# A change to a kernel

A Trainium2 kernel in raw Bass. Each change is traced through the code before it is run; then its result is given, and at the end why.

## The inputs

The reference program's inputs, by name, type and shape:

~~~text
L0_attn_x: float32 [32, 512, 256]
L0_attn_Wq: float32 [256, 256]
L0_attn_bq: float32 [256]
L0_attn_Wk: float32 [256, 256]
L0_attn_bk: float32 [256]
L0_attn_Wv: float32 [256, 256]
L0_attn_bv: float32 [256]
L0_attn_Wo: float32 [256, 256]
L0_attn_bo: float32 [256]
L0_ffn_ln_gamma: float32 [256]
L0_ffn_ln_beta: float32 [256]
L0_ffn_fc1_q: int32 [256, 1024]
L0_ffn_fc1_scales: float32 [2, 1024]
L0_ffn_fc1_bias: float32 [1024]
L0_ffn_fc2_q: int32 [1024, 256]
L0_ffn_fc2_scales: float32 [8, 256]
L0_ffn_fc2_bias: float32 [256]
~~~

## The kernel

This version passes the check below. Parts that the changes do not touch are left out, as marked.

~~~python
from contextlib import ExitStack
import concourse.bass as bass
from concourse import mybir
import numpy as np
F32 = mybir.dt.float32
F32R = mybir.dt.float32r
I32 = mybir.dt.int32
ALU = mybir.AluOpType
ACT = mybir.ActivationFunctionType
P = 128
EPS = 1e-5
class Event:
    def __init__(self, sem, per, step=1, early=0):
        self.sem, self.per, self.step, self.early = sem, per, step, early
    def done(self, instruction):
        return instruction.then_inc(self.sem, self.step)
    def value(self, batch, k):
        return (batch + self.early) * (self.per * self.step) + (k + 1) * self.step
class Waiter:
    def __init__(self, engine, i):
        self.engine, self.i, self.known = engine, i, {}
    def alone(self, event, shift=0, k=None):
        self.need(event, shift, k)
        self.engine.sem_inc(self.idle, 1)
    def need(self, event, shift=0, k=None):
        k = event.per - 1 if k is None else k
        if self.known.get((id(event), shift), -1) >= k:
            return
        self.known[(id(event), shift)] = k
        value = event.value(self.i + shift, k)
        if not isinstance(value, int) or value > 0:
            self.engine.wait_ge(event.sem, value)
def build(nc, x, wq_t, bq, wk_t, bk, wv_t, bv, wo_t, bo, gamma, beta, q1, sc1, b1, q2, sc2, b2, out):
    B, S, D = x.shape
    F = q1.shape[1]
    HEADS = 16
    HD = D // HEADS
    C = S // P
    T = D // P
    HT = HEADS // T
    FT = F // P
    HALF = P // 2
    U = C * T
# ... lines 44 to 47 left out
    SLOTS = 4
# ... lines 49 to 51 left out
    with ExitStack() as ctx:
        def sb(name, shape, dtype=F32):
            return ctx.enter_context(nc.sbuf_tensor(name, shape, dtype))
        def bank(name):
            return ctx.enter_context(nc.psum_tensor(name, [P, 512], F32))
        def sem(name):
# ... lines 58 to 60 left out
        w1_q = sb("w1_q", [P, T, F], F32R)
        w2_hi, w2_lo = sb("w2_hi", [P, FT, D], F32R), sb("w2_lo", [P, FT, D], F32R)
# ... lines 63 to 66 left out
        ones = sb("ones", [P, 1])
        table_warm = sb("table_warm", [P, 1])
# ... lines 69 to 72 left out
        scale_1 = sb("scale_1", [P, T, FT])
        bias_1 = sb("bias_1", [P, FT])
        beta_w1 = sb("beta_w1", [P, T, FT])
        bias_1in = sb("bias_1in", [P, FT])
        gamma_c, beta_c, bv_c = sb("gamma_c", [P, T]), sb("beta_c", [P, T]), sb("bv_c", [P, T])
# ... lines 78 to 81 left out
        x_hat = sb("x_hat", [P, C, D])
# ... lines 83 to 85 left out
        qk = sb("qk", [P, T, S])
        rden_tok = sb("rden_tok", [P, T, C, HT])
        k_stack, q_stack = sb("k_stack", [ROWS, T, PAIRS, S], F32R), sb("q_stack", [ROWS, T, PAIRS, 2, S], F32R)
        k_tok = sb("k_tok", [P, C, D])
        v_pad = sb("v_pad", [P, C, HT * T // 2, 4, HD])
        probs = [sb(f"probs{n}", [P, HT, P]) for n in range(2)]
        state = sb("state", [P, 3, P])
        gt_hi, gt_lo = sb("gt_hi", [P, T, S], F32R), sb("gt_lo", [P, T, S], F32R)
        x1 = sb("x1", [P, C, D])
        hn2 = x_hat
        res = sb("res", [P, C, D])
        silu_f = sb("silu_f", [P, SLOTS, S])
        k_hi, k_lo = (silu_f[:, n * T:(n + 1) * T, :] for n in range(2))
        q_hi, q_lo = (tile_[:, :, :].rearrange("p h q -> p (h q)").rearrange("p (t s) -> p t s", t=T) for tile_ in probs)
        s_hi, s_lo = sb("s_hi", [P, FT, S], F32R), sb("s_lo", [P, FT, S], F32R)
        stats1, stats2 = sb("stats1", [P, C, 6]), sb("stats2", [P, C, 6])
# ... lines 102 to 135 stand in the diff
            return BORROWED[use] if use in BORROWED else ring[RING[use]]
        def ev(name, per, **more):
            return Event(sem(name), per, **more)
# ... lines 139 to 143 left out
        xhat = ev("xhat", 1)
        e_xb = ev("e_xb", 1)
        xt_pe, xt_h, xt_l = ev("xt_pe", T), ev("xt_h", T), ev("xt_l", T)
        qk_pe, qk_exp, qk_clip, phi = ev("qk_pe", 2 * T), ev("qk_exp", 2 * T), ev("qk_clip", 2 * T), ev("phi", 2 * T)
        v_pe, v_sb = ev("v_pe", C // 2), ev("v_sb", C)
        kt_pe, kt_sb = ev("kt_pe", C // 2), ev("kt_sb", C // 2)
        kcum, qkcum = ev("kcum", T), ev("qkcum", T)
# ... lines 151 to 164 left out
        upd_pe, snap = ev("upd_pe", T * (C - 1)), ev("snap", T * (C - 1))
        av_pe = ev("av_pe", U)
        den_pe, rden, rspread, rb_pe, rb_sb = ev("den_pe", 1), ev("rden", 1), ev("rspread", 1), ev("rb_pe", T), ev("rb_sb", T)
# ... lines 168 to 178 stand in the diff
        silu, sh, sl = ev("silu", FT, **F_), ev("sh", FT, **F_), ev("sl", FT, **F_)
        z_pe, e_out = ev("z_pe", C // 2, **F_), ev("e_out", C // 2, **F_)
        store = ev("store", 2, step=16, **F_)
        Waiter.idle = sem("idle")
        p_const, p_bias, p_dma = sem("p_const"), sem("p_bias"), sem("p_dma")
        p_zero, p_late = sem("p_zero"), sem("p_late")
# ... lines 185 to 191 stand in the diff
        def batch_shift(use):
            return -1 if use in FFN_USES else 1 if use in NEXT_USES else 0
        def free_bank(w, use, present):
# ... lines 195 to 208 stand in the diff
                return
            n = USES.index(use)
            m = n - 1
            while m > n - 1 - len(USES):
                earlier = m < 0
                other = USES[m % len(USES)]
                shift = batch_shift(other) - earlier
                exists = other in present or (earlier and not (isinstance(w.i, int) and w.i + shift >= B))
                exists = exists and not (isinstance(w.i, int) and w.i + shift < 0)
                if RING[other] == RING[use] and exists:
                    event, k = LAST_READ[other]
                    w.need(event, shift, k)
                    return
                m -= 1
# ... lines 223 to 229 left out
        def pe_projection(e, w, n, m, s, present):
# ... lines 231 to 234 left out
            cols = slice(m * P, (m + 1) * P)
# ... lines 236 to 245 left out
        def pe_transposes(e, w, src, t, use, present, event, chunk_ready=None):
            free_bank(w, use, present)
            for c in range(C):
                if chunk_ready:
# ... lines 250 to 256 stand in the diff
                w.need(xhat, 1)
                for t in range(T):
                    pe_transposes(e, w, x_hat, t, f"xt{t}", present, xt_pe)
            def ffn_in():
                for t in range(T):
                    pe_transposes(e, w, hn2, t, f"ht{t}", present, ht_pe, lambda c: w.need(e_hn2, -1, c))
            def fc1(j):
                if not Fn:
                    return
# ... lines 266 to 275 stand in the diff
                w.need(sh, -1)
                w.need(sl, -1)
# ... lines 278 to 285 left out
            def fc2_group(j):
# ... lines 287 to 291 left out
                for c in range(C):
# ... lines 293 to 295 left out
                    e.matmul(z, s_hi[:, j, toks], w2_hi[:, j, :], start=(j == 0 and h == 0), stop=False,
                             skip_group_check=True)
                    e.matmul(z, s_hi[:, j, toks], w2_lo[:, j, :], start=False, stop=False, skip_group_check=True)
                    last = e.matmul(z, s_lo[:, j, toks], w2_hi[:, j, :], start=False, stop=(j == FT - 1),
                                    skip_group_check=True)
                    if j == FT - 1 and h:
                        z_pe.done(last)
            def k_transposes(n):
                w.need(phi, 0, 2)
                free_bank(w, f"kt{n}", present)
                for h in range(2):
                    for t in range(T):
                        c = 2 * n + h
                        last = e.transpose(ring_bank(f"kt{n}")[:, (h * T + t) * P:(h * T + t + 1) * P],
                                           phi_k[:, t, c * P:(c + 1) * P], ident[:, :])
# ... lines 311 to 323 stand in the diff
                        need_masked(w, u - 1, r)
                    for n in range(2):
                        pair = 2 * r + n
                        last = e.matmul(sc[r][:, 2 * n * P:2 * (n + 1) * P], k_stack[:, t, pair, toks],
                                        q_stack[:, t, pair, :, toks], start=True, stop=True)
                sc_pe.done(last)
# ... lines 330 to 336 left out
            def update_state(u):
                t, c = divmod(u, C)
                if c == C - 1:
                    return
# ... lines 341 to 352 stand in the diff
                    need_masked(w, u, r)
# ... lines 354 to 359 stand in the diff
                            num[t][32 * pair:32 * pair + 32, c * P:(c + 1) * P],
                            v_pad[:, c, t * HT // 2 + pair, 2 * odd:2 * odd + 2, :],
                            probs[u % 2][:, 2 * pair + odd, :],
# ... lines 363 to 370 stand in the diff
                                        start=(t == 0 and c == 0), stop=True, skip_group_check=True)
                den_pe.done(last)
# ... lines 373 to 379 left out
            def project_kq(m):
                if N:
                    w.need(xt_l, 1)
                    pe_projection(e, w, "k", m, 1, present)
                    pe_projection(e, w, "q", m, 1, present)
            def project_v(n):
                if A:
# ... lines 387 to 410 stand in the diff
                scores(1)
                update_state(1)
# ... lines 413 to 425 left out
            if preparation:
                preparation()
            project_kq(0)
            if A:
# ... lines 430 to 435 stand in the diff
                w.need(at_l)
                for n in range(2):
# ... lines 438 to 443 stand in the diff
            w.need(sc_pe, 0, u)
            if u >= 2:
# ... lines 446 to 448 left out
            masked[r].done(e.tensor_tensor(
                half_probs(u, r), sc[r][:, :].rearrange("p (h q) -> p h q", h=HV),
# ... lines 451 to 456 stand in the diff
            w.alone(ln1_st, s)
            for c in range(C):
                last = e.bn_aggr(mv1[:, c, :], stats1[:, c, :])
            ln1_mv.done(last)
            w.need(ln1_mv, s)
            ln1_ve.done(e.tensor_scalar(ve1[:, :], mv1[:, :, 1], EPS, None, ALU.add))
        def ve_x_hat(e, w, s, c):
            w.need(ln1_r, s)
            w.need(xt_pe, s - 1)
            last = e.tensor_scalar(x_hat[:, c, :], x_in[:, c, :], mv1[:, c, 0:1], rstd1[:, c:c + 1],
                                   ALU.subtract, ALU.mult)
            if c == C - 1:
                xhat.done(last)
# ... lines 470 to 476 stand in the diff
                w.need(qk_exp, s, n)
                w.need(av_pe, s - 1, m * C + C - 1)
# ... lines 479 to 497 left out
            def ffn_scaled(j):
                w.need(f_pe, -1, T * j)
                if j >= SLOTS:
# ... lines 501 to 507 stand in the diff
                    return
                if not A and j + 1 < FT:
                    ffn_scaled(j + 1)
# ... lines 511 to 517 stand in the diff
                    for t in range(T):
                        w.need(q_out[t], 0)
                for r in range(1 if u in POOL_MASKS else 2):
                    mask_half(e, w, u, r)
            def snapshot(u):
# ... lines 523 to 531 left out
                    w.need(av_pe, -1)
# ... lines 533 to 539 stand in the diff
                attn.done(e.tensor_tensor(qk[:, t, :], num[t][:, :], qk[:, t, :], ALU.mult))
            def final(n):
                w.need(z_pe, -1, n)
                w.need(e_res, -1)
                w.need(store, -2)
                cs = slice(2 * n, 2 * n + 2)
# ... lines 546 to 554 stand in the diff
                        out=gt_lo[:, t, :], in0=ring_bank(f"ht{t}")[:, :], scalar=gamma_c[:, t:t + 1],
                        in1=gt_hi[:, t, :].bitcast(F32), op0=ALU.mult, op1=ALU.subtract))
            if N:
                for c in range(C):
                    ve_x_hat(e, w, 1, c)
# ... lines 560 to 572 stand in the diff
                mask(1)
                snapshot(1)
            for u in range(2, U):
                if u < 7:
                    ffn_sum(u + 1)
                if A:
                    mask(u)
# ... lines 580 to 585 stand in the diff
            if A:
                ve_lo(e, w, qk[:, 0, :], gt_hi, gt_lo, 0, at_h, 0, at_l)
            if preparation[1]:
# ... lines 589 to 604 left out
            if Fn:
                final(0)
            if N:
# ... lines 608 to 613 stand in the diff
                    e_x1.done(e.tensor_tensor(x1[:, cs, :], ring_bank(f"wo{n}")[:, :].rearrange("p (c d) -> p c d", c=2),
                                              xb[:, cs, :], ALU.add))
                w.need(e_x1)
# ... lines 617 to 620 left out
                for c in range(C):
                    last = e.bn_aggr(mv2[:, c, :], stats2[:, c, :])
                ln2_mv.done(last)
# ... lines 624 to 640 stand in the diff
                event.done(e.activation(hi[:, t, :], ring_bank(use)[:, :], ACT.Copy))
            def ffn_scaled(j):
                if not (Fn and A):
# ... lines 644 to 649 left out
                f_a.done(e.activation(silu_f[:, j % SLOTS, :], ring_bank(f"f{j}a")[:, :], ACT.Identity,
                                      bias=bias_1[:, j:j + 1], scale=scale_1[:, 0, j:j + 1]))
            def ffn_silu(j):
                if not Fn:
                    return
                slot = silu_f[:, j % SLOTS, :]
# ... lines 656 to 668 left out
            def exponentials(t, s):
                for n in (2 * t, 2 * t + 1):
# ... lines 671 to 678 left out
                    qk_clip.done(e.activation(part, qk_bank(is_q, m)[:, :], ACT.Relu,
# ... lines 680 to 733 stand in the diff
                    w.need(rb_pe, 0, t)
                    rb_sb.done(e.activation(qk[:, t, :], ring_bank(f"rb{t}")[:, :], ACT.Copy))
# ... lines 736 to 752 left out
            def attention_hi(t):
                if A:
                    w.need(attn, 0, t)
                    w.need(f_pe, -1)
                    at_h.done(e.activation(gt_hi[:, t, :], qk[:, t, :], ACT.Copy))
# ... lines 758 to 763 stand in the diff
            if N:
# ... lines 765 to 771 left out
        def po_norm(e, w, s):
# ... lines 773 to 779 stand in the diff
                    return
# ... lines 781 to 788 stand in the diff
                if A and j in POOL_MASKS:
                    w.need(copied, 0, POOL_MASKS.index(j))
                    po_masked.done(e.tensor_tensor(half_probs(j, 1), half_probs(j, 1),
                                                   causal[:, None, :].to_broadcast([P, HV, P]), ALU.mult))
                if A and j == FT - 2:
                    w.need(x_again, 0)
                    e_xb.done(e.tensor_tensor(xb[:, :, :], xb[:, :, :], bias_o[:, None, :].to_broadcast([P, C, D]), ALU.add))
                ffn_lo(j)
            if Fn:
                w.need(res_m, -1)
                e_res.done(e.tensor_tensor(res[:, :, :], res[:, :, :], bias_2[:, None, :].to_broadcast([P, C, D]), ALU.add))
            if N:
                for t in range(T):
                    w.need(kcum, 1, t)
                    w.need(phi, 1, 2 * t + 1)
                    qkcum.done(e.tensor_tensor(qk[:, t, :], qk[:, t, :], phi_q[:, t, :], ALU.mult))
            if A:
                w.need(ln2_ve, 0)
# ... lines 807 to 812 stand in the diff
        def sp_load_again(e, w, s, batch):
            w.need(e_x1, s - 1)
            x_again.done(e.dma_start(xb[:, :, :], x_v[batch]))
        def sp_stack(e, w, t, s):
            w.need(e_kl, s, t)
            for n, part in enumerate((k_hi, k_lo)):
                e.dma_start(k_rows[t, n], part[:, t, :]).then_inc(k_out[t].sem, 16)
            w.need(e_ql, s, t)
            for n, part in enumerate((q_hi, q_lo)):
                e.dma_start(q_rows[t, n], part[:, t, :]).then_inc(q_out[t].sem, 16)
            w.need(k_out[t], s)
            for n, part in enumerate((0, 1, 0)):
                e.dma_start(k_stack[2 * HD * n:2 * HD * (n + 1), t, :, :].bitcast(F32),
                            k_rows[t, part].rearrange("(g r) n -> r g n", g=PAIRS)).then_inc(k_in[t].sem, 16)
            w.need(q_out[t], s)
            for n, part in enumerate((0, 0, 1)):
                for odd in range(2):
                    first = HD * (2 * n + odd)
                    e.dma_start(q_stack[first:first + HD, t, :, odd, :].bitcast(F32),
                                q_rows[t, part].rearrange("(g a r) n -> a r g n", g=PAIRS, a=2)[odd])\
                        .then_inc(q_in[t].sem, 16)
        def sp_iteration(e, i, A, Fn, N, N2, preparation=None):
# ... lines 835 to 848 left out
            if N:
                sp_load_again(e, w, 1, i + 1)
# ... lines 851 to 869 stand in the diff
        def per_feature(ap):
# ... lines 871 to 874 left out
        def _(e):
            e.dma_start(x_in[:, :, :], x_v[0]).then_inc(load.sem, 16)
            src = {"q": wq_t, "k": wk_t, "v": wv_t, "o": wo_t}
            for n in WORDER:
                e.dma_start(stage_of(n), src[n].rearrange("(t p) n -> p t n", p=P)).then_inc(p_wdma[n], 16)
# ... lines 880 to 893 stand in the diff
            sp_iteration(e, -1, False, False, True, True, lambda: e.wait_ge(p_v, V_W1))
# ... lines 895 to 900 stand in the diff
                sp_iteration(e, i, True, True, True, True)
            sp_iteration(e, B - 2, True, True, True, False)
            sp_iteration(e, B - 1, True, True, False, False)
            sp_iteration(e, B, False, True, False, False)
            e.wait_ge(store.sem, store.value(B - 1, 1))
        @block.scalar
        def _(e):
            with nc.allow_non_contiguous_dma("small bias vectors, a feature per partition"):
                for dst, src in ((bias_qk[:, 0, :], bq), (bias_qk[:, 1, :], bk)):
                    e.dma_start(dst, per_feature(src)).then_inc(p_bias, 16)
                for dst, src in ((bv_c[:, :], bv), (beta_c[:, :], beta), (gamma_c[:, :], gamma)):
                    e.dma_start(dst, per_feature(src)).then_inc(p_dma, 16)
            e.wait_ge(p_const, 5)
            e.activation(table_warm[:, 0:1], ones[:, 0:1], ACT.Exp)
# ... lines 915 to 928 stand in the diff
                e.memset(tile_[:], value).then_inc(p_const, 1)
            e.memset(ones[:, :], 1.0).then_inc(p_const, 1)
            e.memset(minus_half[:, :, :], -0.5).then_inc(p_const, 1)
            e.wait_ge(p_const, 6)
            n = 6
            def select(ap, compare, base, pattern, mult, fill):
                nonlocal n
                e.affine_select(out=ap, in_=ap, compare_op=compare, fill=fill, base=base, pattern=pattern,
                                channel_multiplier=mult).then_inc(p_const, 1)
                n += 1
                e.wait_ge(p_const, n)
# ... lines 940 to 943 left out
            select(head_one[:, :], ALU.is_ge, 0, [[-HD, HT]], 1, 0.0)
            select(head_one[:, :], ALU.is_ge, HD - 1, [[HD, HT]], -1, 0.0)
# ... lines 946 to 956 stand in the diff
            def weights_lo(names):
                for n in names:
                    e.wait_ge(p_split_a, WORDER.index(n) + 1)
                    e.tensor_tensor(w_lo[n][:, :, :], stage_of(n), w_hi[n][:, :, :].bitcast(F32), ALU.subtract)\
                        .then_inc(p_split_v, 1)
            def projections():
                weights_lo("kq")
                e.wait_ge(p_bias, 16 * 2)
# ... lines 965 to 989 stand in the diff
                e.tensor_tensor(bias_1[:, :], beta_w1[:, 0, :], bias_1in[:, :], ALU.add).then_inc(p_v, 1)
            def weights_2_lo():
                for n in range(2):
                    e.wait_ge(p_split_a, len(WORDER) + 1 + n)
# ... lines 994 to 1019 stand in the diff
           L0_ffn_fc2_q, L0_ffn_fc2_scales, L0_ffn_fc2_bias):
# ... lines 1021 to 1037 left out
~~~

## The check

Each version is built for the chip and then run in the instruction-level simulator with its race detector on. The run must end, and the outputs must be finite and agree with the reference within bounds. A version can fail by a data race, a semaphore race, a deadlock, NaN or inf, wrong values, a read of memory that it has not written, or a refusal by the build. The simulator fills memory that was never written with NaN and refuses most reads of bytes that still belong to an earlier tile.

## Change 1, to the kernel above

~~~diff
--- before.py
+++ after.py
@@ -102,34 +102,36 @@
         mv1, mv2 = sb("mv1", [P, C, 2]), sb("mv2", [P, C, 2])
         ve1, rstd1 = sb("ve1", [P, C]), sb("rstd1", [P, C])
         ln2_in, ln2_rstd = sb("ln2_in", [P, 2, C]), sb("ln2_rstd", [P, 2, C])
-        res_mul, res_add = sb("res_mul", [P, C]), sb("res_add", [P, C])
+        res_mul, res_add, hn2_add = (sb(n, [P, C]) for n in ("res_mul", "res_add", "hn2_add"))
         stage_qkvo = {n: t for n, t in zip("qkvo", (phi_q, phi_k, k_tok[:, 0:T, :], k_tok[:, T:2 * T, :]))}
         def flat(ap):
             return ap.rearrange("p a n -> p (a n)")
         def by_group(ap):
             return ap.rearrange("p (g n) -> p g n", n=D)
         w1_i = [flat(tile_[:, :, :]).bitcast(I32) for tile_ in (res, xb)]
-        w2_i = [by_group(v_pad[:, 2 * n:2 * n + 2, :, :, :].rearrange("p c r a x -> p (c r a x)")).bitcast(I32) for n in range(2)]
-        sc2_b = [x_hat, x1]
-        w2_f = [res, x1]
+        w2_i = [by_group(flat(silu_f[:, 2 * n:2 * n + 2, :])).bitcast(I32) for n in range(2)]
+        w2_f = sc2_b = [res, x1]
         k_rows, q_rows = (nc.dram_tensor(f"{n}_rows", [T, 2, P, S], F32, kind="Internal").ap() for n in "kq")
         num = [bank(f"num{t}") for t in range(T)]
         state_acc = bank("state_acc")
         sc = [bank(f"sc{r}") for r in range(2)]
         ring = [bank(f"ring{n}") for n in range(3)]
-        RING = {"v1": 1, "ht0": 2, "ht1": 1, "f1a": 0, "f1b": 2, "f2a": 1, "f2b": 0, "f3a": 2, "f3b": 1, "rb0": 0,
+        RING = {"ht0": 0, "v1": 2, "kt1": 1, "f1a": 0, "f1b": 2, "f2a": 1, "f2b": 0, "f3a": 2, "f3b": 1, "rb0": 0,
                 "f4a": 2, "f4b": 1, "f5a": 0, "f5b": 2, "rb1": 1, "f6a": 0, "f6b": 2, "f7a": 1, "f7b": 0,
-                "xt0": 2, "xt1": 1, "k0": 0, "q0": 1, "z0": 2, "wo0": 1, "z1": 0}
+                "xt0": 2, "xt1": 1, "k0": 0, "q0": 1, "z0": 0, "wo0": 2, "z1": 1}
         USES = list(RING)
         NEXT_USES = {"xt0", "xt1", "k0", "q0"}
-        BORROWED = {"v0": state_acc, "kt0": sc[0], "kt1": sc[1], "f0a": num[0], "f0b": num[1], "wo1": num[0]}
+        BORROWED = {"v0": state_acc, "kt0": state_acc, "ht1": num[0], "f0a": num[0], "f0b": num[1], "wo1": num[0]}
         FFN_USES = {"ht0", "ht1", "z0", "z1"} | {f"f{j}{ab}" for j in range(FT) for ab in "ab"}
         def qk_bank(is_q, m):
             return sc[is_q] if m else ring_bank("kq"[is_q] + "0")
-        DEN = slice(T * P, T * P + U * HT)
+        DEN = slice(0, U * HT)
         def den_acc(t, c):
-            n = T * P + (t * C + c) * HT
-            return state_acc[:, n:n + HT]
+            n = (t * C + c) * HT
+            return num[1][:, n:n + HT]
+        TAIL = ((num[0], num[1]), (state_acc, ring[0]), (ring[1], ring[2]))
+        def ffn_bank(j, t, A):
+            return ring_bank(f"f{j}{'ab'[t]}") if A else TAIL[j % 3][t]
         def z_bank(n, A):
             return ring_bank(f"z{n}") if A else sc[n]
         def ring_bank(use):
@@ -168,11 +170,11 @@
         attn, at_h, at_l = ev("attn", T), ev("at_h", T), ev("at_l", T)
         wo_pe, e_x1 = ev("wo_pe", C // 2), ev("e_x1", C // 2)
         ln2_st, ln2_mv, ln2_ve, ln2_r = ev("ln2_st", 1), ev("ln2_mv", 1), ev("ln2_ve", 1), ev("ln2_r", 1)
-        res_c = ev("res_c", 1)
+        res_c, ln2_b = ev("res_c", 1), ev("ln2_b", 1)
         x_again = ev("x_again", 1, step=16)
         e_hn2 = ev("e_hn2", C)
         F_ = dict(early=1)
-        res_m, e_res = ev("res_m", 2, **F_), ev("e_res", 1, **F_)
+        res_m, e_res = ev("res_m", 1, **F_), ev("e_res", 1, **F_)
         ht_pe, ht_h, ht_l = ev("ht_pe", T, **F_), ev("ht_h", T, **F_), ev("ht_l", T, **F_)
         f_pe = ev("f_pe", T * FT, **F_)
         f_a, f_b = ev("f_a", FT, **F_), ev("f_b", FT, **F_)
@@ -185,7 +187,7 @@
         p_wdma = {n: sem(f"p_wdma_{n}") for n in ("k", "q", "v", "o", "1", "2")}
         p_split_a, p_split_v, p_v, p_pe = sem("p_split_a"), sem("p_split_v"), sem("p_v"), sem("p_pe")
         LAST_READ = {
-            "v1": (v_sb, 3), "ht0": (ht_l, 0), "ht1": (ht_l, 1), "rb0": (rb_sb, 0),
+            "ht0": (ht_l, 0), "v1": (v_sb, 3), "kt1": (kt_sb, 1), "rb0": (rb_sb, 0),
             "rb1": (rb_sb, 1), "z0": (e_out, 0), "z1": (e_out, 1), "wo0": (e_x1, 0),
             "xt0": (xt_l, 0), "xt1": (xt_l, 1), "k0": (phi, 0), "q0": (phi, 1),
         } | {f"f{j}{ab}": ((f_a, f_b)["ab".index(ab)], j) for j in range(FT) for ab in "ab"}
@@ -195,14 +197,20 @@
             if use == "v0":
                 w.need(snap, -1)
                 return
-            if use in ("kt0", "kt1"):
-                w.need(phi, 0, 2 + int(use[-1]))
+            if use == "kt0":
+                w.need(v_sb, 0, 1)
+                return
+            if use == "ht1":
+                w.need(e_x1, -1, 1)
                 return
             if use == "f0a":
-                w.need(e_x1, -1, 1)
+                w.need(ht_l, -1, 1)
                 return
             if use == "f0b":
-                w.need(attn, -1, 1)
+                if "rb0" in present:
+                    w.need(rden, 0)
+                else:
+                    w.need(attn, -1, 1)
                 return
             if use == "wo1":
                 w.need(attn, 0, 0)
@@ -250,7 +258,7 @@
                     chunk_ready(c)
                 last = e.transpose(ring_bank(use)[:, c * P:(c + 1) * P], src[:, c, t * P:(t + 1) * P], ident[:, :])
             event.done(last)
-        def pe_iteration(e, i, A, Fn, N, preparation=None):
+        def pe_iteration(e, i, A, Fn, N, N2, preparation=None, bias_products=None):
             w = Waiter(e, i)
             present = {u for u in USES if (Fn if u in FFN_USES else N if u in NEXT_USES else A)}
             def x_transposes():
@@ -266,10 +274,17 @@
                 w.need(ht_l, -1)
                 cols = slice(j * P, (j + 1) * P)
                 for t in range(T):
-                    use = f"f{j}{'ab'[t]}"
-                    free_bank(w, use, present)
-                    e.matmul(ring_bank(use)[:, :], w1_q[:, t, cols], gt_hi[:, t, :], start=True, stop=False)
-                    f_pe.done(e.matmul(ring_bank(use)[:, :], w1_q[:, t, cols], gt_lo[:, t, :], start=False, stop=True))
+                    if A or j == 0:
+                        free_bank(w, f"f{j}{'ab'[t]}", present)
+                    elif j == 1:
+                        w.need(snap, -1)
+                    elif j == 2:
+                        w.need(e_out, -2)
+                    else:
+                        w.need(f_b, -1, j - 3)
+                    bank_ = ffn_bank(j, t, A)
+                    e.matmul(bank_[:, :], w1_q[:, t, cols], gt_hi[:, t, :], start=True, stop=False)
+                    f_pe.done(e.matmul(bank_[:, :], w1_q[:, t, cols], gt_lo[:, t, :], start=False, stop=True))
             def fc2(c):
                 if not Fn:
                     return
@@ -311,13 +326,13 @@
                 kt_pe.done(last)
             def scores(u):
                 t, c = divmod(u, C)
-                if u == 0:
-                    w.need(kt_sb, 0)
                 if c == 0:
                     w.need(k_in[t], 0)
                     w.need(q_in[t], 0)
                 toks = slice(c * P, (c + 1) * P)
                 for r in range(2):
+                    if u == 0:
+                        w.need(phi, 0, 2 + r)
                     if r and u - 1 in POOL_MASKS:
                         w.need(copied, 0, POOL_MASKS.index(u - 1))
                     elif u:
@@ -341,12 +356,11 @@
                 n = t * (C - 1) + c
                 w.need(kt_sb, 0, c // 2)
                 w.need(v_sb, 0, max(c, 1))
-                w.need(rden, 0)
                 if n:
                     w.need(snap, 0, n - 1)
                 upd_pe.done(e.matmul(state_acc[:, t * P:(t + 1) * P], k_tok[:, c, t * P:(t + 1) * P],
                                      v_pad[:, c, t * HT // 2:(t + 1) * HT // 2, 0:4:3, :],
-                                     start=False, stop=True, skip_group_check=True))
+                                     start=(c == 0), stop=True, skip_group_check=True))
             def values(u):
                 t, c = divmod(u, C)
                 for r in range(2):
@@ -354,6 +368,8 @@
                 w.need(v_sb, 0, c)
                 if c == 0 and Fn:
                     w.need(f_b, -1, 0)
+                if u == C:
+                    w.need(rden, 0)
                 for odd in range(2):
                     for pair in range(HT // 2):
                         last = e.matmul(
@@ -363,8 +379,9 @@
                             start=(c == 0 and odd == 0), stop=(odd == 1), skip_group_check=True)
                 av_pe.done(last)
             def denominators():
-                w.need(v_sb, 0, 1)
-                w.need(qkcum, 0)
+                w.need(qkcum, 1)
+                if A:
+                    w.need(attn, 0)
                 for t in range(T):
                     for c in range(C):
                         last = e.matmul(den_acc(t, c), qk[:, t, c * P:(c + 1) * P], head_one[:, :],
@@ -387,24 +404,23 @@
                     w.need(xt_l)
                     pe_tokens(e, w, "v", (xt_hi, xt_lo), f"v{n}", present, v_pe)
             project_v(0)
+            if Fn:
+                ffn_in()
             project_v(1)
             if A:
+                scores(0)
                 k_transposes(0)
                 k_transposes(1)
-            if Fn:
-                ffn_in()
-            if A:
-                denominators()
             fc1(0)
             fc1(1)
             if not A and Fn:
+                fc1(2)
                 for j in range(FT):
-                    if j + 2 < FT:
-                        fc1(j + 2)
+                    if j + 3 < FT:
+                        fc1(j + 3)
                     fc2_group(j)
                 return
             if A:
-                scores(0)
                 update_state(0)
             fc1(2)
             if A:
@@ -430,6 +446,8 @@
                 from_state(U - 1)
                 values(U - 1)
             project_kq(1)
+            if bias_products:
+                bias_products()
             fc2(0)
             fc2(1)
             if A:
@@ -438,6 +456,8 @@
                     pe_tokens(e, w, "o", (gt_hi, gt_lo), f"wo{n}", present, wo_pe)
             fc2(2)
             fc2(3)
+            if N:
+                denominators()
         def half_probs(u, r):
             return probs[u % 2][:, r * HV:(r + 1) * HV, :]
         def mask_half(e, w, u, r):
@@ -451,6 +471,7 @@
                 causal[:, None, :].to_broadcast([P, HV, P]), ALU.mult))
         def ve_norm_x(e, w, s):
             w.need(load, s)
+            w.need(xhat, s - 1)
             for c in range(C):
                 last = e.bn_stats(stats1[:, c, :], x_in[:, c, :])
             ln1_st.done(last)
@@ -470,7 +491,7 @@
         def ve_lo(e, w, bank_, hi, lo, t, hi_event, shift, event):
             w.need(hi_event, shift, t)
             event.done(e.tensor_tensor(lo[:, t, :], bank_, hi[:, t, :].bitcast(F32), ALU.subtract))
-        def ve_iteration(e, i, A, Fn, N, preparation=(None, None)):
+        def ve_iteration(e, i, A, Fn, N, N2, preparation=(None, None, None)):
             w = Waiter(e, i)
             def features(n, s):
                 m, is_q = n // 2, n % 2
@@ -501,7 +522,7 @@
                     w.need(sl, -1, j - SLOTS)
                 else:
                     w.need(sl, -2)
-                f_a.done(e.tensor_scalar(silu_f[:, j % SLOTS, :], ring_bank(f"f{j}a")[:, :], scale_1[:, 0, j:j + 1],
+                f_a.done(e.tensor_scalar(silu_f[:, j % SLOTS, :], ffn_bank(j, 0, A)[:, :], scale_1[:, 0, j:j + 1],
                                          bias_1[:, j:j + 1], ALU.mult, ALU.add))
             def ffn_sum(j):
                 if not Fn:
@@ -511,7 +532,7 @@
                 w.need(f_a, -1, j)
                 w.need(f_pe, -1, T * j + 1)
                 slot = silu_f[:, j % SLOTS, :]
-                f_b.done(e.scalar_tensor_tensor(out=slot, in0=ring_bank(f"f{j}b")[:, :], scalar=scale_1[:, 1, j:j + 1],
+                f_b.done(e.scalar_tensor_tensor(out=slot, in0=ffn_bank(j, 1, A)[:, :], scalar=scale_1[:, 1, j:j + 1],
                                                 in1=slot, op0=ALU.mult, op1=ALU.add))
             def mask(u):
                 if u == 0:
@@ -533,7 +554,7 @@
                 snap.done(e.tensor_tensor(state[:, n % 3, :], state_acc[:, t * P:(t + 1) * P], head_ones[:, :], ALU.mult))
             def reciprocals():
                 w.need(den_pe, 0)
-                rden.done(e.reciprocal(rden_tok[:, :, :, :], state_acc[:, DEN].rearrange("p (t c h) -> p t c h", t=T, c=C)))
+                rden.done(e.reciprocal(rden_tok[:, :, :, :], num[1][:, DEN].rearrange("p (t c h) -> p t c h", t=T, c=C)))
             def attention(t):
                 w.need(rb_sb, 0, t)
                 w.need(av_pe, 0, t * C + C - 1)
@@ -546,9 +567,15 @@
                 e_out.done(e.scalar_tensor_tensor(
                     out=clip[:, n, :], in0=z_bank(n, A)[:, :], scalar=0.5,
                     in1=res[:, cs, :].rearrange("p c d -> p (c d)"), op0=ALU.mult, op1=ALU.add))
-            if N:
-                ve_norm_x(e, w, 1)
+            if A:
+                reciprocals()
             if Fn:
+                w.need(res_c, -1)
+                w.need(e_out, -2)
+                for c in range(C):
+                    last = e.tensor_scalar(res[:, c, :], x1[:, c, :], res_mul[:, c:c + 1], res_add[:, c:c + 1],
+                                           ALU.mult, ALU.add)
+                res_m.done(last)
                 for t in range(T):
                     w.need(ht_h, -1, t)
                     ht_l.done(e.scalar_tensor_tensor(
@@ -560,13 +587,12 @@
             if preparation[0]:
                 preparation[0]()
             if A:
-                reciprocals()
+                mask(0)
             if Fn and not A:
                 ffn_scaled(0)
             ffn_sum(0)
             ffn_sum(1)
             if A:
-                mask(0)
                 snapshot(0)
             ffn_sum(2)
             if A:
@@ -580,6 +606,8 @@
                     snapshot(u)
                     if u == 5:
                         attention(0)
+                        if preparation[2]:
+                            preparation[2]()
                 if N and u == 6:
                     for t in range(T):
                         ve_lo(e, w, ring_bank(f"xt{t}")[:, :], xt_hi, xt_lo, t, xt_h, 1, xt_l)
@@ -608,6 +636,7 @@
                 cumulate(1, 1)
             if A:
                 w.need(e_xb)
+                w.need(res_m, -1)
                 for n in range(2):
                     w.need(wo_pe, 0, n)
                     cs = slice(2 * n, 2 * n + 2)
@@ -624,17 +653,18 @@
                 w.need(ln2_mv, 0)
                 e.tensor_scalar(ln2_in[:, 0, :], mv2[:, :, 1], EPS, None, ALU.add)
                 ln2_ve.done(e.tensor_scalar(ln2_in[:, 1, :], mv2[:, :, 1], 1.0 + EPS, EPS * EPS, ALU.mult, ALU.add))
+            if N2:
+                ve_norm_x(e, w, 2)
+            if A:
                 w.need(ln2_r, 0)
-                w.need(ht_pe, -1)
-                for c in range(C):
-                    e_hn2.done(e.tensor_scalar(hn2[:, c, :], x1[:, c, :], mv2[:, c, 0:1], ln2_rstd[:, 1, c:c + 1],
-                                               ALU.subtract, ALU.mult))
+                ln2_b.done(e.scalar_tensor_tensor(out=hn2_add[:, :], in0=mv2[:, :, 0], scalar=-1.0, in1=ln2_rstd[:, 1, :],
+                                                  op0=ALU.mult, op1=ALU.mult))
                 e.tensor_scalar(res_mul[:, :], ln2_rstd[:, 0, :], 1.0, None, ALU.add)
                 res_c.done(e.scalar_tensor_tensor(out=res_add[:, :], in0=mv2[:, :, 0], scalar=-1.0, in1=ln2_rstd[:, 0, :],
                                                   op0=ALU.mult, op1=ALU.mult))
             if Fn:
                 final(1)
-        def ac_iteration(e, i, A, Fn, N):
+        def ac_iteration(e, i, A, Fn, N, N2, preparation=None):
             w = Waiter(e, i)
             def transposed_hi(use, t, pe_event, hi, shift, event):
                 w.need(pe_event, shift, t)
@@ -680,54 +710,45 @@
                                               bias=bias_qkm[:, 1 - is_q, m:m + 1], scale=-1.0))
                     w.need(qk_clip, s, n)
                     qk_exp.done(e.activation(part, part, ACT.Exp, scale=-1.0))
-            def residual(n):
-                if Fn:
-                    w.need(res_c, -1)
-                    w.need(e_out, -2, n)
-                    for c in (2 * n, 2 * n + 1):
-                        last = e.activation(res[:, c, :], x1[:, c, :], ACT.Identity, bias=res_add[:, c:c + 1],
-                                            scale=res_mul[:, c:c + 1])
-                    res_m.done(last)
-            if Fn:
-                e.activation(table_warm[:, 0:1], ones[:, 0:1], ACT.Silu)
-            if A:
-                residual(0)
-            for c in range(C):
-                if A:
-                    w.need(v_pe, 0, c // 2)
+            def values_out(n):
+                for c in (2 * n, 2 * n + 1):
+                    w.need(v_pe, 0, n)
                     if c == 0:
                         w.need(av_pe, -1)
                     h = c % 2
                     v_sb.done(e.activation(
                         v_pad[:, c, :, 0:4:3, :],
-                        ring_bank(f"v{c // 2}")[:, h * D:(h + 1) * D].rearrange("p (r a x) -> p r a x", a=2, x=HD),
+                        ring_bank(f"v{n}")[:, h * D:(h + 1) * D].rearrange("p (r a x) -> p r a x", a=2, x=HD),
                         ACT.Copy))
-                if A and c == 1:
-                    residual(1)
-            if A:
+            if Fn:
+                e.activation(table_warm[:, 0:1], ones[:, 0:1], ACT.Silu)
+                w.need(ln2_b, -1)
+                for c in range(C):
+                    e_hn2.done(e.activation(hn2[:, c, :], x1[:, c, :], ACT.Identity, bias=hn2_add[:, c:c + 1],
+                                            scale=ln2_rstd[:, 1, c:c + 1]))
+            if A:
+                values_out(0)
+            if Fn:
+                for t in range(T):
+                    w.need(wo_pe, -1)
+                    w.need(ht_pe, -1, t)
+                    ht_h.done(e.activation(gt_hi[:, t, :], ring_bank(f"ht{t}")[:, :], ACT.Copy,
+                                           scale=gamma_c[:, t:t + 1]))
+            if A:
+                w.need(rden, 0)
+                rspread.done(e.activation(qk[:, :, :].rearrange("p t (c h x) -> p (t c h) x", c=C, x=HD),
+                                          rden_tok[:, :, :, :].rearrange("p t c h -> p (t c h)")[:, :, None]
+                                          .to_broadcast([P, U * HT, HD]), ACT.Copy))
+                values_out(1)
                 for n in range(2):
                     w.need(kt_pe, 0, n)
                     w.need(upd_pe, -1)
                     kt_sb.done(e.activation(k_tok[:, 2 * n:2 * n + 2, :],
                                             ring_bank(f"kt{n}")[:, :].rearrange("p (c d) -> p c d", c=2), ACT.Copy))
-            if Fn:
-                for t in range(T):
-                    w.need(wo_pe, -1)
-                    w.need(ht_pe, -1, t)
-                    ht_h.done(e.activation(gt_hi[:, t, :], ring_bank(f"ht{t}")[:, :], ACT.Copy,
-                                           scale=gamma_c[:, t:t + 1]))
-            if not A:
-                residual(0)
-                residual(1)
             ffn_scaled(0)
             ffn_scaled(1)
             ffn_silu(0)
             ffn_scaled(2)
-            if A:
-                w.need(rden, 0)
-                rspread.done(e.activation(qk[:, :, :].rearrange("p t (c h x) -> p (t c h) x", c=C, x=HD),
-                                          rden_tok[:, :, :, :].rearrange("p t c h -> p (t c h)")[:, :, None]
-                                          .to_broadcast([P, U * HT, HD]), ACT.Copy))
             ffn_silu(1)
             def reciprocals_out(t):
                 if A:
@@ -758,6 +779,8 @@
             attention_hi(0)
             ffn_silu(FT - 2)
             ffn_silu(FT - 1)
+            if preparation:
+                preparation()
             if N:
                 e.activation(table_warm[:, 0:1], ones[:, 0:1], ACT.Exp)
                 exponentials(0, 1)
@@ -773,7 +796,7 @@
             w.need(ln1_ve, s)
             w.need(xhat, s - 1)
             ln1_r.done(e.tensor_tensor(rstd1[:, :], ve1[:, :], minus_half[:, 0, :], ALU.pow))
-        def po_iteration(e, i, A, Fn, N):
+        def po_iteration(e, i, A, Fn, N, N2):
             w = Waiter(e, i)
             def ffn_lo(j):
                 if not Fn:
@@ -781,8 +804,6 @@
                 w.need(sh, -1, j)
                 w.need(z_pe, -2)
                 sl.done(e.tensor_tensor(s_lo[:, j, :], silu_f[:, j % SLOTS, :], s_hi[:, j, :].bitcast(F32), ALU.subtract))
-            if N:
-                po_norm(e, w, 1)
             ffn_lo(0)
             ffn_lo(1)
             for j in range(2, FT):
@@ -807,6 +828,8 @@
                 w.need(e_hn2, -1)
                 w.need(res_c, -1)
                 ln2_r.done(e.tensor_tensor(ln2_rstd[:, :, :], ln2_in[:, :, :], minus_half[:, :, :], ALU.pow))
+            if N2:
+                po_norm(e, w, 2)
         def sp_load(e, w, s, batch):
             w.need(xhat, s - 1)
             load.done(e.dma_start(x_in[:, :, :], x_v[batch]))
@@ -851,19 +874,20 @@
             if Fn:
                 sp_store(1)
         def run(e, iteration, ffn_preparation=None, **first):
-            iteration(e, 0, True, False, True, **first)
+            iteration(e, 0, True, False, True, True, **first)
             if ffn_preparation:
                 ffn_preparation()
-            with e.Fori(1, B - 1) as i:
-                iteration(e, i, True, True, True)
-            iteration(e, B - 1, True, True, False)
-            iteration(e, B, False, True, False)
+            with e.Fori(1, B - 2) as i:
+                iteration(e, i, True, True, True, True)
+            iteration(e, B - 2, True, True, True, False)
+            iteration(e, B - 1, True, True, False, False)
+            iteration(e, B, False, True, False, False)
         def early(e, *events):
             for v in events:
                 e.sem_inc(v.sem, v.per * v.step)
         block = ctx.enter_context(nc.Block())
         WORDER = "kqvo"
-        V_BIAS_O, V_W1, V_W2, V_BIAS_2 = 3, 4, 5, 6
+        V_W1, V_BIAS_O, V_BETA, V_W2, V_BIAS_2 = 3, 4, 5, 6, 7
         CONSTS = 6 + 6 + 1 + 1
         def stage_of(n):
             return stage_qkvo[n][:, 0:T, 0:D]
@@ -880,14 +904,6 @@
             e.dma_start(bias_o[:, :], on_all(bo)).then_inc(p_dma, 16)
             for t in range(T):
                 e.dma_start(w1_i[t], q1[t * P:(t + 1) * P, :]).then_inc(p_wdma["1"], 16)
-            for n in (1, 0):
-                e.dma_start(w2_i[n], q2[n * F // 2:(n + 1) * F // 2, :].rearrange("(g p) n -> p g n", p=P))\
-                    .then_inc(p_wdma["2"], 16)
-                if n == 0:
-                    e.wait_ge(xt_pe.sem, xt_pe.value(0, T - 1))
-                e.dma_start(sc2_b[n][:, :, :],
-                            sc2[n * FT // 2:(n + 1) * FT // 2, :].rearrange("(a g) n -> a g n", a=1)
-                            .to_broadcast([P, FT // 2, D])).then_inc(p_wdma["2"], 16)
             early(e, store)
             e.wait_ge(p_const, CONSTS - 1)
             e.wait_ge(p_zero, 1)
@@ -895,6 +911,12 @@
             with nc.allow_non_contiguous_dma("small vectors of the FFN, a feature per partition"):
                 for dst, src in ((bias_1in[:, :], b1), *((scale_1[:, t, :], sc1[t]) for t in range(T))):
                     e.dma_start(dst, per_feature(src)).then_inc(p_late, 16)
+            for n in range(2):
+                e.dma_start(w2_i[n], q2[n * F // 2:(n + 1) * F // 2, :].rearrange("(g p) n -> p g n", p=P))\
+                    .then_inc(p_wdma["2"], 16)
+                e.dma_start(sc2_b[n][:, :, :],
+                            sc2[n * FT // 2:(n + 1) * FT // 2, :].rearrange("(a g) n -> a g n", a=1)
+                            .to_broadcast([P, FT // 2, D])).then_inc(p_wdma["2"], 16)
             e.dma_start(bias_2[:, :], on_all(b2)).then_inc(p_late, 16)
             sp_iteration(e, 0, True, False, True, True)
             with e.Fori(1, B - 2) as i:
@@ -915,14 +937,16 @@
             for n in WORDER:
                 e.wait_ge(p_wdma[n], 16)
                 e.activation(w_hi[n][:, :, :], stage_of(n), ACT.Copy).then_inc(p_split_a, 1)
-            early(e, ht_h, silu, sh, f_a, res_m)
+            early(e, ht_h, silu, sh, f_a)
             e.wait_ge(p_v, 2)
-            ac_iteration(e, -1, False, False, True)
+            ac_iteration(e, -1, False, False, True, True)
             e.wait_ge(p_const, CONSTS)
-            e.wait_ge(p_v, V_W2)
-            for n in range(2):
-                e.activation(w2_hi[:, n * FT // 2:(n + 1) * FT // 2, :], w2_f[n][:, :, :], ACT.Copy).then_inc(p_split_a, 1)
-            run(e, ac_iteration)
+            def weights_2_hi():
+                e.wait_ge(p_v, V_W2)
+                for n in range(2):
+                    e.activation(w2_hi[:, n * FT // 2:(n + 1) * FT // 2, :], w2_f[n][:, :, :], ACT.Copy)\
+                        .then_inc(p_split_a, 1)
+            run(e, ac_iteration, preparation=weights_2_hi)
         @block.gpsimd
         def _(e):
             for tile_, value in ((ident, 0.0), (head_ones, 1.0), (causal, 1.0), (head_one, 1.0)):
@@ -946,11 +970,10 @@
             select(causal[:, :], ALU.is_ge, 0, [[1, P]], -1, 0.0)
             e.memset(q_stack[:, 0, :, :, :].bitcast(F32), 0.0).then_inc(p_const, 1)
             early(e, e_res, sl)
-            def zero_values():
-                e.wait_ge(p_v, V_W2)
-                e.memset(v_pad[:, :, :, :, :], 0.0).then_inc(p_const, 1)
-            po_iteration(e, -1, False, False, True)
-            zero_values()
+            po_norm(e, Waiter(e, -1), 1)
+            e.wait_ge(xhat.sem, xhat.value(0, 0))
+            e.memset(v_pad[:, :, :, :, :], 0.0).then_inc(p_const, 1)
+            po_iteration(e, -1, False, False, True, True)
             run(e, po_iteration, lambda: e.wait_ge(p_v, V_BIAS_2))
         @block.vector
         def _(e):
@@ -965,25 +988,30 @@
                 e.tensor_scalar(bias_qk1[:, :, :], bias_qk[:, :, :], 1.0, None, ALU.add).then_inc(p_v, 1)
                 e.tensor_scalar(bias_qkm[:, :, :], bias_qk[:, :, :], -1.0, None, ALU.mult).then_inc(p_v, 1)
             e.memset(q_stack[:, 1, :, :, :].bitcast(F32), 0.0).then_inc(p_zero, 1)
-            early(e, ht_l, f_b, e_out)
-            ve_iteration(e, -1, False, False, True, (projections, lambda: weights_lo("vo")))
+            early(e, ht_l, f_b, e_out, res_m)
+            ve_norm_x(e, Waiter(e, -1), 1)
+            def weights_1():
+                weights_lo("vo")
+                e.wait_ge(p_wdma["1"], 16 * T)
+                for t in range(T):
+                    last = e.tensor_scalar(w1_q[:, t, :], w1_i[t], -128.0, None, ALU.add)
+                last.then_inc(p_v, 1)
+            def weights_2():
+                e.wait_ge(p_wdma["2"], 16 * 4)
+                for n in range(2):
+                    last = e.scalar_tensor_tensor(out=w2_f[n][:, :, :], in0=w2_i[n], scalar=-128.0,
+                                                  in1=sc2_b[n][:, :, :], op0=ALU.add, op1=ALU.mult)
+                last.then_inc(p_v, 1)
+            ve_iteration(e, -1, False, False, True, True, (projections, weights_1, None))
             e.wait_ge(p_pe, 1)
             e.tensor_tensor(bias_o[:, :], num[0][:, 0:D], bias_o[:, :], ALU.add).then_inc(p_v, 1)
-            e.wait_ge(p_wdma["1"], 16 * T)
-            for t in range(T):
-                last = e.tensor_scalar(w1_q[:, t, :], w1_i[t], -128.0, None, ALU.add)
-            last.then_inc(p_v, 1)
-            e.wait_ge(p_wdma["2"], 16 * 4)
-            e.wait_ge(p_v, V_W1)
-            for n in range(2):
-                last = e.scalar_tensor_tensor(out=w2_f[n][:, :, :], in0=w2_i[n], scalar=-128.0, in1=sc2_b[n][:, :, :], op0=ALU.add, op1=ALU.mult)
-            last.then_inc(p_v, 1)
+            e.tensor_scalar(beta_w1[:, :, :], num[0][:, D:D + T * FT].rearrange("p (t j) -> p t j", t=T), 1.0, None,
+                            ALU.mult).then_inc(p_v, 1)
             def ffn_preparation():
                 e.wait_ge(p_late, 16 * 4)
                 e.tensor_scalar(bias_2[:, :], bias_2[:, :], 0.5, None, ALU.mult).then_inc(p_v, 1)
-                e.wait_ge(p_pe, 2)
-                e.tensor_tensor(beta_w1[:, :, :], num[1][:, 0:T * FT].rearrange("p (t j) -> p t j", t=T), scale_1[:, :, :],
-                                ALU.mult).then_inc(p_v, 1)
+                e.wait_ge(p_v, V_BETA)
+                e.tensor_tensor(beta_w1[:, :, :], beta_w1[:, :, :], scale_1[:, :, :], ALU.mult).then_inc(p_v, 1)
                 e.wait_ge(p_v, V_BIAS_2 + 1)
                 e.tensor_tensor(beta_w1[:, 0, :], beta_w1[:, 0, :], beta_w1[:, 1, :], ALU.add).then_inc(p_v, 1)
                 e.wait_ge(p_v, V_BIAS_2 + 2)
@@ -994,26 +1022,27 @@
                     rows = slice(n * FT // 2, (n + 1) * FT // 2)
                     last = e.tensor_tensor(w2_lo[:, rows, :], w2_f[n][:, :, :], w2_hi[:, rows, :].bitcast(F32), ALU.subtract)
                 last.then_inc(p_split_v, 1)
-            run(e, ve_iteration, ffn_preparation, preparation=(None, weights_2_lo))
+                e.wait_ge(p_split_v, len(WORDER) + 1)
+            run(e, ve_iteration, ffn_preparation, preparation=(None, weights_2_lo, weights_2))
         @block.tensor
         def _(e):
             e.wait_ge(p_const, 7)
             early(e, ht_pe, f_pe, z_pe)
-            pe_iteration(e, -1, False, False, True, lambda: e.wait_ge(p_split_v, 2))
-            e.wait_ge(p_dma, 16 * 4)
-            for t in range(T):
-                last = e.matmul(num[0][:, 0:D], bv_c[:, t:t + 1].to_broadcast([P, P]), stage_of("o")[:, t, :],
-                                start=(t == 0), stop=(t == T - 1))
-            last.then_inc(p_pe, 1)
-            e.wait_ge(p_split_v, len(WORDER))
-            def ffn_preparation():
+            def bias_products():
+                e.wait_ge(p_dma, 16 * 4)
+                for t in range(T):
+                    e.matmul(num[0][:, 0:D], bv_c[:, t:t + 1].to_broadcast([P, P]), stage_of("o")[:, t, :],
+                                    start=(t == 0), stop=(t == T - 1))
                 e.wait_ge(p_v, V_W1)
                 for t in range(T):
                     for j in range(FT):
-                        last = e.matmul(num[1][:, t * FT + j:t * FT + j + 1], w1_q[:, t, j * P:(j + 1) * P].bitcast(F32),
+                        n = D + t * FT + j
+                        last = e.matmul(num[0][:, n:n + 1], w1_q[:, t, j * P:(j + 1) * P].bitcast(F32),
                                         beta_c[:, t:t + 1], start=True, stop=True)
                 last.then_inc(p_pe, 1)
-            run(e, pe_iteration, ffn_preparation)
+            pe_iteration(e, -1, False, False, True, True, lambda: e.wait_ge(p_split_v, 2), bias_products)
+            e.wait_ge(p_split_v, len(WORDER))
+            run(e, pe_iteration)
 _INS = ["x", "wq_t", "bq", "wk_t", "bk", "wv_t", "bv", "wo_t", "bo", "gamma", "beta", "q1", "sc1", "b1", "q2", "sc2", "b2"]
 def kernel(L0_attn_x, L0_attn_Wq, L0_attn_bq, L0_attn_Wk, L0_attn_bk, L0_attn_Wv, L0_attn_bv, L0_attn_Wo, L0_attn_bo,
            L0_ffn_ln_gamma, L0_ffn_ln_beta, L0_ffn_fc1_q, L0_ffn_fc1_scales, L0_ffn_fc1_bias,
~~~

### Trace

1. Hunks in order.
   - Buffers: `hn2_add` is new. `w2_i` moves from `v_pad` to `silu_f`, and `w2_f = sc2_b = [res, x1]`.
   - Banks: `RING` is reordered. `kt0` goes to `state_acc`, `kt1` to ring 1, `ht1` to `num[0]`, the denominators to `num[1]`. `TAIL` gives three bank pairs for the last iteration.
   - Events: `ln2_b` is added; `res_m` has per 1.
   - `free_bank`: new rules for `kt0`, `ht1`, `f0a`, `f0b`.
   - PE: `N2`, `bias_products`; fc1 waits; scores(0) comes earlier; `start=(c == 0)` in the state update; denominators run one batch ahead at the end of the iteration.
   - Vector: `reciprocals` first, the residual moved in, mask(0) earlier, `ve_norm_x(2)` at the tail.
   - ScalarE: hn2 moved in. Pool: `po_norm(2)`.
   - Setup: `p_v` counts, w2 DMA order, `v_pad` memset, `beta_w1` through `num[0]`.

2. Denominators in `num[1]`. At the end of iteration i PE writes batch i+1's sums after `w.need(qkcum, 1)` and `w.need(attn, 0)`, so batch i's reader of `num[1]` is done. The next writer is f0b, which waits `w.need(rden, 0)`. At i=0 there is no f0b, and values(4) waits through `if u == C`. At i=B-1 N is false, nothing is written, and f0b at i=B waits `attn`. `head_one` at i=-1: PE waited only `p_const` 7, but `qkcum` comes from Pool after its selects. Ordered.

3. `state_acc`: v0, then kt0, then state. v0 waits `snap`; kt0 waits `w.need(v_sb, 0, 1)`, the second of v0's two copies; update_state(0) waits `kt_sb` 0. With `start=(c == 0)`, t=0 sums c=0,1,2 and is finished before t=1 starts and clears the bank's bits. The Trainium skill's page on PSUM says that such a start clears bits over the whole bank and not data; no open group is harmed.

4. Is ring 0 free for ht0 at i=1? The walk back meets z0 with shift -2, met by the early increments, yet iteration 0 ran no z0; its last use was k0. PE's denominators at the end of iteration 0 waited `qkcum`, which waited `phi` of 2t+1 for batch 1, so k0 and q0 had been read. The same covers kt1 in ring 1. At i=0 kt1 skips z1 (batch below 0) and meets q0, `phi` 1.

5. Other ring uses in PE's order: f1a after ht0 (`ht_l` 0), f1b after v1 (`v_sb` 3), f2a after kt1 (`kt_sb` 1), z0 after k0, wo0 after xt0, z1 after q0. USES has the same order. z0 now needs phi(1,0) before final(0) on Vector; the features calls lie in left-out lines, so that order is not readable. scores(0) waits `phi` 2+r, the reader of `sc[r]` for m=1.

6. `num[0]`: ht1 waits `e_x1` 1, f0a waits `ht_l` 1, values(0) waits `f_b` 0. At i=0 the readers of the bias products are Vector instructions before its run; values(0) waits for mask(0) on that engine, issued later.

7. Tail, i=B. j=1 uses `state_acc` and ring 0: `snap` of B-1 is waited, and ring 0 held ht0, closed by fc1's `w.need(ht_l, -1)`. j=2 uses rings 1 and 2: z1 by `e_out` -2, wo0 by `e_x1`, which ht1 already waited. j=3 waits `f_b` 0, which follows `f_a` 0. Both tail readers go through `ffn_bank`.

8. hn2 on ScalarE writes `x_hat`. Could PE still be transposing batch i's x? ScalarE waited `xt_pe` for both t in iteration i-1, in its own xt copies. Vector's next x_hat follows `ht_l`, which waited `ht_h` and so `ht_pe`. `hn2_add` is written by Vector before `ln2_b`, which ScalarE waits; its rewrite follows `ln2_r`, which waits `e_hn2` -1.

9. Residual on Vector: it waits `res_c` -1 and `e_out` -2 before overwriting `res`. Pool's `e_res` waits `res_m`. The x1 overwrite waits `res_m` and follows `ht_h`, hence ScalarE's hn2 reads. At i=0 `res_m` is met by its early increment, now on Vector.

10. Norm two batches ahead. `ve_norm_x(2)` waits `load` i+2 and `xhat` i+1, so `mv1` and `rstd1` are free. SP's `sp_store(1)` is last in its iteration, so it cannot hold the load behind final(1), which now comes later on Vector. Pool's `ln2_r` comes before `po_norm(2)`, and Vector gives `ln2_ve`, then `ln1_ve`, then waits `ln2_r`: no cycle.

11. Counts on `p_v`: two bias scalings, W1=3, bias_o=4, beta=5, w2=6, bias_2=7, then 8 and 9 for the next two. These match the constants. `p_const`: 6+6+1+1=14, with `v_pad` last; ScalarE waits 14 before writing values.

12. Pool's add of `bias_o` lost the wait in `zero_values`. Is it ordered? A Pool mask in iteration 0 waits `copied`, which follows scores of that u, which wait Vector's mask of u-1, after the `bias_o` write. `POOL_MASKS` is left out; any member up to 6 closes this, since the mask stands before the add at j=6.

13. w2 in `silu_f`. Half n is 4×256=1024 words, equal to two slots of 512. It overlaps `k_hi` and `k_lo` of batch 0. SP issues it after `sp_iteration(-1)`, and each `sp_stack` ends past `w.need(k_out[t], s)`; that both stacks run there is in left-out lines. `res` and `xb` held w1, and SP waited `p_v` 3. Vector's `weights_2` waits 64. ScalarE's `weights_2_hi` stands before `exponentials(0, 1)`, so batch 1's k parts come after the w2 reads. `weights_2_lo` waits `p_split_a` 5 and 6 and ends before x1 is written.
    - Cycle? ScalarE needs attn 0 first, given at u=5 just before `weights_2`; none seen.

14. `bias_products` reads `stage_of("o")` in `k_tok`; the first overwrite there waits `kt_pe`, later on PE. Columns 256..271 of `num[0]` are disjoint from `bias_o`'s 0..255.

15. Early scores(0) needs `k_in`/`q_in` only, and mask(0) needs `sc_pe` and `q_out`; neither depends on fc1. The f1b wait on `v_sb` 3 depends on `rden`, the first thing Vector does.

16. Weighing: no printed line yields a fault. The riskiest new access is the w2 DMA into `silu_f` over the k parts, closed by `w.need(k_out[t], s)` if both stacks run there; next is z0 behind phi(1,0). A pass is forecast, with doubt from the left-out lines.

Verdict before the run: it passes the check (chance of passing: 72 in 100).

### Result

The version passed the check. It also gave the right result on a Trainium2 chip.

## Why change 1 passed

A near version failed with a data race:

~~~text
PsumBankConflict: PSUM bank conflict (core 0): DVE READ(num0) and the earlier PE WRITE(num0) both use PSUM bank 0, partitions 0-31, and nothing orders them: the earlier instruction is PE instruction #50 and engine DVE is only synchronized with PE instructions through #34.
Prior Instruction I-2031 :  PE Matmult out=[dt.float32@num0_set+271:[[512, 128], [1, 1]]] in=[dt.float32@beta_c_set+1:[[2, 128], [1, 1]], dt.float32@w1_q_set+1920:[[2048, 128], [1, 128]]] start_tensor_calc=True stop_tensor_calc=True tile_size=(128, 128) tile_position=(0, 0)  update:S[p_pe]++1
[cut]
~~~

From that version to this one:

~~~diff
--- before.py
+++ after.py
@@ -1006,5 +1006,4 @@
             e.wait_ge(p_pe, 1)
             e.tensor_tensor(bias_o[:, :], num[0][:, 0:D], bias_o[:, :], ALU.add).then_inc(p_v, 1)
-            e.wait_ge(p_pe, 2)
             e.tensor_scalar(beta_w1[:, :, :], num[0][:, D:D + T * FT].rearrange("p (t j) -> p t j", t=T), 1.0, None,
                             ALU.mult).then_inc(p_v, 1)
@@ -1033,7 +1032,6 @@
                 e.wait_ge(p_dma, 16 * 4)
                 for t in range(T):
-                    last = e.matmul(num[0][:, 0:D], bv_c[:, t:t + 1].to_broadcast([P, P]), stage_of("o")[:, t, :],
+                    e.matmul(num[0][:, 0:D], bv_c[:, t:t + 1].to_broadcast([P, P]), stage_of("o")[:, t, :],
                                     start=(t == 0), stop=(t == T - 1))
-                last.then_inc(p_pe, 1)
                 e.wait_ge(p_v, V_W1)
                 for t in range(T):
~~~

Both bias products share one bank. PE writes the bv·Wo product to `num[0][:, 0:D]`, columns 0 to 255, then sixteen beta columns, 256 to 271. Vector reads the first part in the `bias_o` line.

In this version the only increment is `last.then_inc(p_pe, 1)` after the beta loop, so `e.wait_ge(p_pe, 1)` covers both groups. The Trainium skill's TensorE page states that matmuls complete in program order, so one increment on the last is enough.

The near version also incremented after the first group. Vector's wait for 1 passed there while PE could still write the beta columns. The message names the write at `num0_set+271`, which is 256 + 8 + 7: the last beta column, t=1, j=7. PE #50 minus #34 is 16 = T·FT, so Vector was synchronized only through the first group. The read is likely the `bias_o` one, because the old `e.wait_ge(p_pe, 2)` stood before the beta read.

The deciding rule, from the skill's PSUM page and the message, is that a collision goes by bank and 32-partition quadrant, so disjoint columns do not help. There is no cycle: PE's `e.wait_ge(p_v, V_W1)` is met by `weights_1`, which Vector issues before it waits on `p_pe`.

The trace in hindsight. The forecast was right. One step is false in part: step 15 says that the early scores(0) needs `k_in`/`q_in` only, but the diff adds `w.need(phi, 0, 2 + r)` for `u == 0`, as step 5 itself says. The conclusion of step 15 stands, because that wait is on `phi` of batch i, which PE's `denominators` at the end of the iteration before had already waited for through `qkcum`, so it does not depend on this iteration's fc1. The most fragile place was only half closed: step 14 observes that columns 256..271 are "disjoint from `bias_o`'s 0..255", which is true but does not answer a rule that goes by bank, and no step quotes the `p_pe` increment or wait. Step 6 closes only the later reuse of `num[0]`, through a helper whose body is left out.

Steps 5, 10 and 13 rest partly on left-out lines: the place of the features calls, the place of SP's load, and whether both stacks run before the w2 load. The pass settles these doubts for the checked run.

To carry over. When two products are placed in one PSUM bank and another engine reads the first, check that its wait covers the last PE write to that bank, not only the columns read.
